# Rework of the PSUM layout, matmul grouping and save path in the edge-endpoint projection phase (project_ends)

A Trainium2 kernel in raw Bass, reviewed for correctness before it was run.

## The reference

~~~python
import numpy as np
import jax
import jax.numpy as jnp
def _softmax(x, axis=-1):
    return jax.nn.softmax(x, axis=axis)
def _gelu(x):
    return jax.nn.gelu(x, approximate=True)
def _silu(x):
    return jax.nn.silu(x)
def _sigmoid(x):
    return jax.nn.sigmoid(x)
def _layernorm(x, axis=-1, eps=1e-05):
    m = jnp.mean(x, axis=axis, keepdims=True)
    v = jnp.var(x, axis=axis, keepdims=True)
    return (x - m) / jnp.sqrt(v + eps)
def _scatter_add(tgt, idx, src, axis=0):
    return tgt.at[idx].add(src)
def _segment_sum(src, seg, n):
    return jax.ops.segment_sum(src, seg, n)
kernel_name = 'mk_gnn_preln_d4_gnn_r64_2df694'
def setup_inputs(seed: int=0):
    np.random.seed(seed)
    _w = jnp.asarray
    def _rec_inputs():
        import jax
        import jax.numpy as jnp
        _gk = jax.random.key(seed)
        x = -0.000202 + 1 * jax.random.normal(jax.random.fold_in(_gk, 1), (50000, 128), jnp.float32)
        src = jax.random.randint(jax.random.fold_in(_gk, 2), (12500,), 0, 50000, jnp.int32)
        dst = jnp.minimum((50000 * jax.random.uniform(jax.random.fold_in(_gk, 3), (12500,)) ** 2.0).astype(jnp.int32), 49999)
        _o = jnp.argsort(dst, stable=True)
        src = src[_o]
        dst = dst[_o]
        edge_attr_128 = 5.93493e-05 + 1.00006 * jax.random.normal(jax.random.fold_in(_gk, 12), (12500, 128), jnp.float32)
        return (x, src, dst, edge_attr_128)
    x, src, dst, edge_attr_128 = _rec_inputs()
    def _L0_gnn_setup():
        import jax, jax.numpy as jnp
        import numpy as np
        N_NODES = 50000
        N_EDGES = 25000
        IN_DIM = 128
        HEADS = 4
        OUT_DIM = 32
        LEAKY_SLOPE = 0.2
        BETA = 0.5
        C = 1.2
        key = jax.random.key(seed)
        k1, k2, k3, k4, k5, k6 = jax.random.split(key, 6)
        x = jax.random.normal(k1, (N_NODES, IN_DIM), dtype=jnp.float32)
        edge_index = jax.random.randint(k2, (2, N_EDGES), 0, N_NODES, dtype=jnp.int64)
        glorot = 1.0 / np.sqrt(IN_DIM)
        W = jax.random.uniform(k3, (IN_DIM, HEADS * OUT_DIM), jnp.float32, -glorot, glorot)
        att_src = jax.random.uniform(k4, (HEADS, OUT_DIM), jnp.float32, -glorot, glorot)
        att_dst = jax.random.uniform(k5, (HEADS, OUT_DIM), jnp.float32, -glorot, glorot)
        bias = jnp.zeros((HEADS * OUT_DIM,), jnp.float32)
        return {'x': x, 'edge_index': edge_index, 'W': W, 'att_src': att_src, 'att_dst': att_dst, 'bias': bias}
    _L0_gnn_all = _L0_gnn_setup()
    _L0_gnn_in = {k: v for k, v in _L0_gnn_all.items() if k in ('W', 'att_src', 'att_dst', 'bias')}
    del _L0_gnn_all
    def _L1_gnn_setup():
        import jax, jax.numpy as jnp
        import numpy as np
        N_NODES = 50000
        N_EDGES = 9375
        HIDDEN = 128
        N_GRAPHS = 32
        key = jax.random.key(seed)
        ks = jax.random.split(key, 8)
        x = jax.random.normal(ks[0], (N_NODES, HIDDEN), dtype=jnp.float32)
        edge_index = jax.random.randint(ks[1], (2, N_EDGES), 0, N_NODES, dtype=jnp.int64)
        edge_attr = jax.random.normal(ks[2], (N_EDGES, HIDDEN), dtype=jnp.float32)
        u = jax.random.normal(ks[3], (N_GRAPHS, HIDDEN), dtype=jnp.float32)
        batch = jax.random.randint(ks[4], (N_NODES,), 0, N_GRAPHS, dtype=jnp.int64)
        s1 = 1.0 / np.sqrt(2 * HIDDEN)
        s2 = 1.0 / np.sqrt(HIDDEN)
        W1 = jax.random.uniform(ks[5], (2 * HIDDEN, HIDDEN), jnp.float32, -s1, s1)
        b1 = jnp.zeros((HIDDEN,), jnp.float32)
        W2 = jax.random.uniform(ks[6], (HIDDEN, HIDDEN), jnp.float32, -s2, s2)
        b2 = jnp.zeros((HIDDEN,), jnp.float32)
        return {'x': x, 'edge_index': edge_index, 'edge_attr': edge_attr, 'u': u, 'batch': batch, 'W1': W1, 'b1': b1, 'W2': W2, 'b2': b2}
    _L1_gnn_all = _L1_gnn_setup()
    _L1_gnn_in = {k: v for k, v in _L1_gnn_all.items() if k in ('u', 'W1', 'b1', 'W2', 'b2')}
    del _L1_gnn_all
    def _L2_gnn_setup():
        import jax, jax.numpy as jnp
        import numpy as np
        N_NODES = 100000
        N_EDGES = 25000
        IN_CH = 128
        OUT_CH = 128
        key = jax.random.key(seed)
        k1, k2, k3, k4 = jax.random.split(key, 4)
        x = jax.random.normal(k1, (N_NODES, IN_CH), dtype=jnp.float32)
        edge_index = jax.random.randint(k2, (2, N_EDGES), 0, N_NODES, dtype=jnp.int64)
        bound = 1.0 / np.sqrt(IN_CH)
        W = jax.random.uniform(k3, (OUT_CH, IN_CH), minval=-bound, maxval=bound, dtype=jnp.float32)
        b = jax.random.uniform(k4, (OUT_CH,), minval=-bound, maxval=bound, dtype=jnp.float32)
        return {'x': x, 'edge_index': edge_index, 'W': W, 'b': b}
    _L2_gnn_all = _L2_gnn_setup()
    _L2_gnn_in = {k: v for k, v in _L2_gnn_all.items() if k in ('W', 'b')}
    del _L2_gnn_all
    def _L3_gnn_setup():
        import jax, jax.numpy as jnp
        import numpy as np
        N = 50000
        E = 12500
        IN_DIM = 128
        HID = 64
        HEADS = 4
        OUT_DIM = 128
        def _gat_conv(x, src, dst, W, a_src, a_dst, bias, heads, out_ch):
            n = x.shape[0]
            h = (x @ W).reshape(n, heads, out_ch)
            alpha_s = jnp.einsum('nhc,hc->nh', h, a_src)
            alpha_d = jnp.einsum('nhc,hc->nh', h, a_dst)
            e = jax.nn.leaky_relu(alpha_s[src] + alpha_d[dst], 0.2)
            m = jax.ops.segment_max(e, dst, num_segments=n)
            m = jnp.where(jnp.isfinite(m), m, 0.0)
            ex = jnp.exp(e - m[dst])
            denom = jax.ops.segment_sum(ex, dst, num_segments=n)
            alpha = ex / denom[dst]
            out = jax.ops.segment_sum(alpha[:, :, None] * h[src], dst, num_segments=n)
            return out.reshape(n, heads * out_ch) + bias
        key = jax.random.key(seed)
        ks = jax.random.split(key, 12)
        s = lambda fan: 1.0 / np.sqrt(fan)
        return {'features': jax.random.normal(ks[0], (N, IN_DIM), jnp.float32), 'edge_index': jax.random.randint(ks[1], (2, E), 0, N, jnp.int64), 'W1': jax.random.normal(ks[2], (IN_DIM, HEADS * HID), jnp.float32) * s(IN_DIM), 'att_src1': jax.random.normal(ks[3], (HEADS, HID), jnp.float32) * s(HID), 'att_dst1': jax.random.normal(ks[4], (HEADS, HID), jnp.float32) * s(HID), 'bias1': jnp.zeros((HEADS * HID,), jnp.float32), 'W2': jax.random.normal(ks[5], (HEADS * HID, OUT_DIM), jnp.float32) * s(HEADS * HID), 'att_src2': jax.random.normal(ks[6], (1, OUT_DIM), jnp.float32) * s(OUT_DIM), 'att_dst2': jax.random.normal(ks[7], (1, OUT_DIM), jnp.float32) * s(OUT_DIM), 'bias2': jnp.zeros((OUT_DIM,), jnp.float32)}
    _L3_gnn_all = _L3_gnn_setup()
    _L3_gnn_in = {k: v for k, v in _L3_gnn_all.items() if k in ('W1', 'att_src1', 'att_dst1', 'bias1', 'W2', 'att_src2', 'att_dst2', 'bias2')}
    del _L3_gnn_all
    return {'x': x, 'src': src, 'dst': dst, 'edge_attr_128': edge_attr_128, 'L0_gnn_W': _L0_gnn_in['W'], 'L0_gnn_att_src': _L0_gnn_in['att_src'], 'L0_gnn_att_dst': _L0_gnn_in['att_dst'], 'L0_gnn_bias': _L0_gnn_in['bias'], 'L1_gnn_u': _L1_gnn_in['u'], 'L1_gnn_W1': _L1_gnn_in['W1'], 'L1_gnn_b1': _L1_gnn_in['b1'], 'L1_gnn_W2': _L1_gnn_in['W2'], 'L1_gnn_b2': _L1_gnn_in['b2'], 'L2_gnn_W': _L2_gnn_in['W'], 'L2_gnn_b': _L2_gnn_in['b'], 'L3_gnn_W1': _L3_gnn_in['W1'], 'L3_gnn_att_src1': _L3_gnn_in['att_src1'], 'L3_gnn_att_dst1': _L3_gnn_in['att_dst1'], 'L3_gnn_bias1': _L3_gnn_in['bias1'], 'L3_gnn_W2': _L3_gnn_in['W2'], 'L3_gnn_att_src2': _L3_gnn_in['att_src2'], 'L3_gnn_att_dst2': _L3_gnn_in['att_dst2'], 'L3_gnn_bias2': _L3_gnn_in['bias2']}
def reference(x, src, dst, edge_attr_128, L0_gnn_W, L0_gnn_att_src, L0_gnn_att_dst, L0_gnn_bias, L1_gnn_u, L1_gnn_W1, L1_gnn_b1, L1_gnn_W2, L1_gnn_b2, L2_gnn_W, L2_gnn_b, L3_gnn_W1, L3_gnn_att_src1, L3_gnn_att_dst1, L3_gnn_bias1, L3_gnn_W2, L3_gnn_att_src2, L3_gnn_att_dst2, L3_gnn_bias2):
    import jax
    import jax.numpy as jnp
    def _L0_gnn_ref(x, edge_index, W, att_src, att_dst, bias):
        import jax, jax.numpy as jnp
        import numpy as np
        N_NODES = 50000
        N_EDGES = 25000
        IN_DIM = 128
        HEADS = 4
        OUT_DIM = 32
        LEAKY_SLOPE = 0.2
        BETA = 0.5
        C = 1.2
        N = x.shape[0]
        H, D = att_src.shape
        loop = jnp.arange(N, dtype=edge_index.dtype)
        src = jnp.concatenate([edge_index[0], loop])
        dst = jnp.concatenate([edge_index[1], loop])
        xp = (x @ W).reshape(N, H, D)
        a_src = jnp.einsum('nhd,hd->nh', xp, att_src)
        a_dst = jnp.einsum('nhd,hd->nh', xp, att_dst)
        alpha = jax.nn.leaky_relu(a_src[src] + a_dst[dst], LEAKY_SLOPE)
        amax = jax.ops.segment_max(alpha, dst, num_segments=N)
        e = jnp.exp(alpha - amax[dst])
        denom = jax.ops.segment_sum(e, dst, num_segments=N)
        w = e / (denom[dst] + 1e-16)
        msg = xp[src] * w[:, :, None]
        out = jax.ops.segment_sum(msg, dst, num_segments=N).reshape(N, H * D)
        z = out + bias
        return BETA * z + (C - BETA) * (z * jax.nn.sigmoid(z))
    def _L1_gnn_ref(x, edge_index, edge_attr, u, batch, W1, b1, W2, b2):
        import jax, jax.numpy as jnp
        import numpy as np
        N_NODES = 50000
        N_EDGES = 9375
        HIDDEN = 128
        N_GRAPHS = 32
        col = edge_index[1]
        agg = jax.ops.segment_sum(edge_attr, col, num_segments=x.shape[0])
        combined = jnp.concatenate([x, agg], axis=1)
        h = jax.nn.relu(combined @ W1 + b1)
        return h @ W2 + b2
    def _L2_gnn_ref(x, edge_index, W, b):
        import jax, jax.numpy as jnp
        import numpy as np
        N_NODES = 100000
        N_EDGES = 25000
        IN_CH = 128
        OUT_CH = 128
        n = x.shape[0]
        src, dst = (edge_index[0], edge_index[1])
        agg = jax.ops.segment_sum(x[src], dst, num_segments=n)
        ones_e = jnp.ones((edge_index.shape[1],), dtype=x.dtype)
        neighbor_count = jax.ops.segment_sum(ones_e, dst, num_segments=n)
        neighbor_count = jnp.maximum(neighbor_count, 1.0)[:, None]
        agg = (x + agg) / (1.0 + neighbor_count)
        out = agg @ W.T + b
        return jax.nn.leaky_relu(out, negative_slope=0.2)
    def _L3_gnn_ref(features, edge_index, W1, att_src1, att_dst1, bias1, W2, att_src2, att_dst2, bias2):
        import jax, jax.numpy as jnp
        import numpy as np
        N = 50000
        E = 12500
        IN_DIM = 128
        HID = 64
        HEADS = 4
        OUT_DIM = 128
        def _gat_conv(x, src, dst, W, a_src, a_dst, bias, heads, out_ch):
            n = x.shape[0]
            h = (x @ W).reshape(n, heads, out_ch)
            alpha_s = jnp.einsum('nhc,hc->nh', h, a_src)
            alpha_d = jnp.einsum('nhc,hc->nh', h, a_dst)
            e = jax.nn.leaky_relu(alpha_s[src] + alpha_d[dst], 0.2)
            m = jax.ops.segment_max(e, dst, num_segments=n)
            m = jnp.where(jnp.isfinite(m), m, 0.0)
            ex = jnp.exp(e - m[dst])
            denom = jax.ops.segment_sum(ex, dst, num_segments=n)
            alpha = ex / denom[dst]
            out = jax.ops.segment_sum(alpha[:, :, None] * h[src], dst, num_segments=n)
            return out.reshape(n, heads * out_ch) + bias
        n = features.shape[0]
        loops = jnp.arange(n, dtype=edge_index.dtype)
        src = jnp.concatenate([edge_index[0], loops])
        dst = jnp.concatenate([edge_index[1], loops])
        act = lambda v: jax.nn.leaky_relu(v, 0.2)
        x = _gat_conv(features, src, dst, W1, att_src1, att_dst1, bias1, HEADS, HID)
        x = act(x)
        x = _gat_conv(x, src, dst, W2, att_src2, att_dst2, bias2, 1, OUT_DIM)
        x = act(x)
        return x + features
    edge_index = jnp.stack([src, dst])
    batch0 = jnp.zeros((50000,), jnp.int32)
    h = jnp.maximum(_layernorm(x, axis=-1), 0.0)
    x = x + _L0_gnn_ref(h, edge_index, L0_gnn_W, L0_gnn_att_src, L0_gnn_att_dst, L0_gnn_bias)
    h = jnp.maximum(_layernorm(x, axis=-1), 0.0)
    x = x + _L1_gnn_ref(h, edge_index, edge_attr_128, L1_gnn_u, batch0, L1_gnn_W1, L1_gnn_b1, L1_gnn_W2, L1_gnn_b2)
    h = jnp.maximum(_layernorm(x, axis=-1), 0.0)
    x = x + _L2_gnn_ref(h, edge_index, L2_gnn_W, L2_gnn_b)
    h = jnp.maximum(_layernorm(x, axis=-1), 0.0)
    x = x + _L3_gnn_ref(h, edge_index, L3_gnn_W1, L3_gnn_att_src1, L3_gnn_att_dst1, L3_gnn_bias1, L3_gnn_W2, L3_gnn_att_src2, L3_gnn_att_dst2, L3_gnn_bias2)
    return x
_drawn_inputs = setup_inputs
def setup_inputs(seed=0):
    import zlib
    import numpy as np
    out = dict(_drawn_inputs(seed))
    spreads = {'L0_gnn_bias': (0.0, 0.1),
     'L1_gnn_b1': (0.0, 0.1),
     'L1_gnn_b2': (0.0, 0.1),
     'L3_gnn_bias1': (0.0, 0.281),
     'L3_gnn_bias2': (0.0, 0.1)}
    factors = {'L0_gnn_att_src': 8.0,
     'L0_gnn_att_dst': 57.467,
     'L3_gnn_att_src1': 22.556,
     'L3_gnn_att_dst1': 64.0,
     'L3_gnn_att_src2': 25.527,
     'L3_gnn_att_dst2': 64.0}
    for name, (base, spread) in spreads.items():
        noise = np.random.default_rng([zlib.crc32(name.encode()), seed]).standard_normal(out[name].shape)
        drawn = base * np.exp(spread * noise) if base else spread * noise
        out[name] = jnp.asarray(drawn.astype(out[name].dtype))
    for name, factor in factors.items():
        out[name] = (out[name] * factor).astype(out[name].dtype)
    return out
~~~

## The kernel before

This version passed the check below.

Parts that the change does not touch are left out, as marked.

~~~python
from contextlib import ExitStack
import concourse.bass as bass
from concourse import mybir
F32 = mybir.dt.float32
I32 = mybir.dt.int32
ALU = mybir.AluOpType
ACT = mybir.ActivationFunctionType
AX = mybir.AxisListType.X
P = 128
D = 128
TG = 4
NS = 4
GROUP = P * TG
EPS = 1e-5
SLOPE = 0.2
BIG = 1e30
def past(eng, sem, value):
    if isinstance(value, int) and value <= 0:
        return
    eng.wait_ge(sem, value)
class Chain:
    def __init__(self, eng, sem):
# ... lines 23 to 38 left out
def alone(eng):
    eng.nop(nofuse=True)
def run_slots(eng, chain, units, order, ns=NS):
    lags = [lag for _, lag in order]
    chain = chain or Chain(eng, None)
# ... lines 44 to 92 left out
def load_weights(nc, ctx, a):
    w = Net()
    def sb(name, shape, dt=F32):
        return ctx.enter_context(nc.sbuf_tensor(name, shape, dt))
# ... lines 97 to 118 left out
    with ExitStack() as tmp:
        att = [tmp.enter_context(nc.sbuf_tensor(f"att{k}", [P, n], F32))
               for k, n in enumerate((D, D, C3 * P, C3 * P, D, D))]
        prod = tmp.enter_context(nc.sbuf_tensor("prod", [P, 8, C3 * P], F32))
        w2t = tmp.enter_context(nc.psum_tensor("w2t", [P, D], F32))
        loaded = tmp.enter_context(nc.semaphore("weights_loaded"))
        ident_step = tmp.enter_context(nc.semaphore("ident_step"))
        prod_ready = tmp.enter_context(nc.semaphore("prod_ready"))
        w2_turned = tmp.enter_context(nc.semaphore("w2_turned"))
# ... lines 128 to 148 left out
        def _(pool):
            pool.memset(w.half[:, :], -0.5)
            pool.memset(w.ones[:, :], 1.0)
            pool.memset(w.ident[:, :], 0.0).then_inc(ident_step, 1)
            pool.wait_ge(ident_step, 1)
            pool.affine_select(out=w.ident[:, :], in_=w.ident[:, :], compare_op=ALU.not_equal, fill=1.0,
                               base=0, pattern=[[-1, P]], channel_multiplier=1).then_inc(ident_step, 1)
        @block.tensor
        def _(pe):
            pe.wait_ge(ident_step, 2)
            pe.wait_ge(loaded, 16 * len(loads))
            pe.transpose(w2t[:, :], w.w2raw[:, :], w.ident[:, :]).then_inc(w2_turned, 1)
        @block.vector
        def _(dve):
            dve.wait_ge(loaded, 16 * len(loads))
            folds = [(w.w0[:, 0:D], att[0][:, :], H0, w.w0[:, D:D + H0]),
                     (w.w0[:, 0:D], att[1][:, :], H0, w.w0[:, D + H0:D + 2 * H0]),
# ... lines 166 to 170 left out
            for n, (weight, row, heads, out) in enumerate(folds):
                width = weight.shape[1]
                dve.tensor_tensor(prod[:, n, 0:width], weight, row, ALU.mult).then_inc(prod_ready, 1)
            for n, (weight, row, heads, out) in enumerate(folds):
                width = weight.shape[1]
# ... lines 176 to 180 left out
def dense_pass(nc, w, x_dram, tables, out_dram):
    t2_dram, t3_dram, t4_dram = tables
    N = x_dram.shape[0]
# ... lines 184 to 188 left out
    with ExitStack() as ctx:
        def sb(name, shape, dt=F32):
            return [ctx.enter_context(nc.sbuf_tensor(f"d_{name}{s}", shape, dt)) for s in range(NS)]
        def pb(name, shape):
            return [ctx.enter_context(nc.psum_tensor(f"d_{name}{s}", shape, F32)) for s in range(NS)]
        def sem(name):
            return ctx.enter_context(nc.semaphore("d_" + name))
        def banks(pa):
            return pa[:, :, :].rearrange("p t n -> p (t n)").rearrange("p (b t n) -> p b t n", b=2, t=TG)
        X = sb("x", [P, TG, D])
# ... lines 199 to 202 left out
        XH = sb("xh", [P, TG, D])
        OUT = sb("out", [P, TG, D])
        H = sb("h", [P, TG, D])
        HT = sb("ht", [P, TG, P])
# ... lines 207 to 214 left out
        G = sb("g", [P, TG, D + 2])
        Z4 = sb("z4", [P, TG, D])
        L4 = sb("l4", [P, TG, D])
        ST = [sb(f"st{k}", [P, TG, 6]) for k in range(4)]
        MV = [sb(f"mv{k}", [P, TG, 2]) for k in range(4)]
        VE = [sb(f"ve{k}", [P, TG]) for k in range(4)]
        RS = [sb(f"rs{k}", [P, TG]) for k in range(4)]
        NM = [sb(f"nm{k}", [P, TG]) for k in range(4)]
        PA = pb("pa", [P, TG, 2 * D])
        PT = [banks(pa)[:, 0] for pa in PA]
        PB = [banks(pa)[:, 1] for pa in PA]
# ... lines 226 to 254 left out
        def _(sp):
# ... lines 256 to 267 left out
            for stored in (x2_stored, x3_stored, g_stored, out_stored):
                for s in range(NS):
                    sp.wait_ge(stored[s], 16 * len(range(s, groups, NS)))
        @block.gpsimd
        def _(pool):
# ... lines 273 to 300 left out
        def _(act):
            chain = Chain(act, None)
            def turn(k):
                def stage(u, s, r):
                    act.wait_ge(turned[k], u + 1)
                    act.activation(HT[s][:, :, :], PT[s][:, :, :], ACT.Copy).then_inc(ht_ready[k], 1)
                return stage
            def norm(k):
# ... lines 309 to 320 left out
            def z1(u, s, r):
                act.wait_ge(mm1_done, u + 1)
                act.activation(Z1T[s][:, :, :], PB[s][:, :, :], ACT.Relu, bias=w.b1[:, 0:1]).then_inc(z1_ready, 1)
            def c1(u, s, r):
                act.wait_ge(mm3_done, u + 1)
# ... lines 326 to 329 left out
            def g(u, s, r):
                act.wait_ge(mm4_done, u + 1)
                past(act, g_stored[s], 16 * r)
                past(act, z4_ready, u + 1 - NS)
                act.activation(G[s][:, :, :], PA[s][:, :, 0:D + 2], ACT.Copy).then_inc(g_ready, 1)
            run_slots(act, chain, groups, [
                (turn(1), 1), (c1, 3), (z1, 1), (norm(0), 0), (turn(0), 0), (norm(3), 2), (g, 3), (s0, 0),
                (norm(2), 1), (turn(3), 2), (turn(2), 1), (norm(1), 0)])
        @block.tensor
        def _(pe):
            chain = Chain(pe, None)
            def turn(k):
# ... lines 342 to 348 left out
                return stage
            def mm(k, weight, acc, done):
                def stage(u, s, r):
                    pe.wait_ge(ht_ready[k], u + 1)
                    for j in range(TG):
                        last = pe.matmul(acc[s][:, j, :], HT[s][:, j, :], weight, start=True, stop=True)
                    last.then_inc(done, 1)
                return stage
            def mm1(u, s, r):
                pe.wait_ge(ht_ready[1], u + 1)
                pe.matmul(PB[s][:, :, :], w.w1x[:, :], HT[s][:, :, :], start=True, stop=True).then_inc(mm1_done, 1)
            def mm1b(u, s, r):
                pe.wait_ge(z1_ready, u + 1)
# ... lines 362 to 364 left out
            def mm3(u, s, r):
                pe.wait_ge(ht_ready[3], u + 1)
                pa = PA[s][:, :, :].rearrange("p t n -> p (t n)").rearrange("p (c n) -> p c n", c=C3)
                for c in range(C3):
# ... lines 369 to 383 left out
        def _(dve):
# ... lines 385 to 417 left out
            def x2(u, s, r):
# ... lines 419 to 421 left out
                past(dve, x3_ready, u + 1 - NS)
                dve.tensor_tensor(X2[s][:, :, :], PT[s][:, :, :], X1B[s][:, :, :], ALU.add).then_inc(x2_ready, 1)
            def z2(u, s, r):
                dve.wait_ge(mm2_done, u + 1)
# ... lines 426 to 445 left out
class Phase:
    def __init__(self, nc, name, ns=NS):
        self.ns = ns
        self.nc, self.name, self.ctx, self.sems = nc, name, ExitStack(), []
    def sb(self, name, shape, dt=F32):
        return self.ctx.enter_context(self.nc.sbuf_tensor(f"{self.name}_{name}", shape, dt))
# ... lines 452 to 455 left out
    def pbs(self, name, shape):
        return [self.ctx.enter_context(self.nc.psum_tensor(f"{self.name}_{name}{s}", shape, F32)) for s in range(self.ns)]
    def stream_sems(self, name):
        return [self.sem(f"{name}{s}") for s in range(self.ns)]
    def pb2(self, name, shape):
        return [self.ctx.enter_context(self.nc.psum_tensor(f"{self.name}_{name}{s}", shape, F32)) for s in range(2)]
    def sem(self, name):
        self.sems.append(self.nc.alloc_semaphore(f"{self.name}_{name}"))
# ... lines 464 to 484 left out
def load_edges(nc, ctx, w, a):
    e = Edges()
    E = a["dst"].shape[0]
    R = max(r for r in range(1, P + 1) if E % r == 0 and (E // r) % TG == 0)
    T = E // R
    assert (T // TG) >= 4
    e.R, e.T, e.units = R, T, T // TG
    def sb(name, shape, dt=F32):
        return ctx.enter_context(nc.sbuf_tensor("e_" + name, shape, dt))
# ... lines 494 to 509 left out
    DX = ph.sb("dx", [R, T + 2], I32)
    DF = ph.sb("df", [R, T + 2])
    CONTN = ph.sb("contn", [R, T])
    TRAIL = ph.sb("trail", [R, T])
    ROWF = ph.sb("rowf", [R, T])
    SAME = ph.sb("same", [R, len(e.shifts), T])
    ONES = ph.sb("ones", [R, T])
    CNT = ph.sb("cnt", [R, T])
    HEADS = ph.sb("heads", [R, R])
    TAILS = ph.sb("tails", [R, R])
    EF = ph.sb("ef", [R, R])
    HB, TB = ph.pb2("pm", [R, R])
    CC = ph.ctx.enter_context(nc.psum_tensor("mask_cc", [R, 1], F32))
# ... lines 523 to 526 left out
    with nc.Block() as block, nc.allow_non_contiguous_dma("one index per partition"):
# ... lines 528 to 545 left out
        def _(pe):
            pe.wait_ge(mats_ready, 2)
            pe.transpose(HB[:, :], HEADS[:, :], w.ident[0:R, 0:R]).then_inc(turned, 1)
            pe.transpose(TB[:, :], TAILS[:, :], w.ident[0:R, 0:R]).then_inc(turned, 1)
            pe.wait_ge(tri_ready, 2)
            pe.wait_ge(cnt_ready, 1)
            pe.matmul(CC[:, :], e.carry[:, :], CNT[:, T - 1:T], start=True, stop=True).then_inc(cnt_carried, 1)
        @block.vector
        def _(dve):
# ... lines 555 to 596 left out
def edge_softmax(nc, w, e, name, H, as_src, as_self, ad_self, eps, out, spread):
    R, T = e.R, e.T
    ph = Phase(nc, name)
    A = ph.sb("a", [R, H, T])
    AS = ph.sb("as", [R, H, T])
    L = ph.sb("l", [R, H, T])
    LS = ph.sb("ls", [R, H, T])
    F = ph.sb("f", [R, H, T])
    B = ph.sb("b", [R, H, T])
    FAR = ph.sb("far", [R, 2 * H, T])
    OWN = ph.sb("own", [R, 2 * H, T])
    ENDS = ph.sb("ends", [R, 2, H, R])
    PICK = ph.sb("pick", [R, 2, H, R])
    CM = ph.sb("cm", [R, 2, H])
    DEN = ph.sb("den", [R, H, T])
    DT = ph.sb("dt", [R, H])
    PE_ENDS = [ph.ctx.enter_context(nc.psum_tensor(f"{name}_pe{d}", [R, H, P], F32)) for d in range(2)]
    PE_OWN = [ph.ctx.enter_context(nc.psum_tensor(f"{name}_po{d}", [R, H, P], F32)) for d in range(2)]
    PD = ph.ctx.enter_context(nc.psum_tensor(f"{name}_pd", [R, H], F32))
# ... lines 616 to 620 left out
    with nc.Block() as block:
        @block.tensor
        def _(pe):
# ... lines 624 to 634 left out
            pe.wait_ge(tails_ready, 1)
            pe.matmul(PD[:, :], e.carry[:, :], DT[:, :], start=True, stop=True).then_inc(tails_carried, 1)
        @block.scalar
        def _(act):
# ... lines 639 to 642 left out
        def _(dve):
# ... lines 644 to 648 left out
            def from_slot_on(m, heads_):
                for k, shift in enumerate(e.shifts):
                    n = T - shift
                    link(dve.tensor_tensor(FAR[:, 0:heads_, 0:n], m[:, :, shift:T],
# ... lines 653 to 686 left out
            from_slot_on(B, H)
            for d, (m, t) in enumerate(((F, T - 1), (B, 0))):
                for h in range(H):
                    dve.tensor_copy(ENDS[:, d, h, :], m[:, h, t:t + 1].to_broadcast([R, R])).then_inc(ends_ready, 1)
            dve.wait_ge(ends_turned, 1)
            for d, pen in enumerate((e.penf, e.penb)):
                last = dve.tensor_tensor(PICK[:, d, :, :], PE_ENDS[d][:, :, 0:R],
                                         pen[:, None, :].to_broadcast([R, H, R]), ALU.add)
# ... lines 695 to 724 left out
def gather_rows(pool, chain, table, index, stage, tile, done, u):
    alone(pool)
    n = chain.add(pool.tensor_copy(stage[:, :], index[:, bass.ds(u * TG, TG)]))
    chain.upto(n)
    alone(pool)
    for j in range(TG):
        pool.indirect_dma_start(out=tile[:, j, :], out_offset=None, in_=table,
                                in_offset=bass.IndirectOffsetOnAxis(ap=stage[:, j:j + 1], axis=0)).then_inc(done, 16)
def scatter_rows(pool, chain, table, index, stage, tile, done, u):
    alone(pool)
    n = chain.add(pool.tensor_copy(stage[:, :], index[:, bass.ds(u * TG, TG)]))
    chain.upto(n)
    alone(pool)
    for j in range(TG):
        pool.indirect_dma_start(out=table, out_offset=bass.IndirectOffsetOnAxis(ap=stage[:, j:j + 1], axis=0),
                                in_=tile[:, j, :], in_offset=None, bounds_check=table.shape[0] - 1,
                                oob_is_err=False).then_inc(done, 16)
def project_ends(nc, w, e, name, source_table, keep_dst, weight, main, att, normed):
    R, units = e.R, e.units
    ph = Phase(nc, name)
    XG, H = (ph.sbs(n, [R, 2, TG, D]) for n in ("xg", "h"))
    IDX = ph.sbs("idx", [R, 2, TG], I32)
    HT = ph.sbs("ht", [P, 2, TG, P])
    ST, MV, VE, RS = (ph.sbs(n, [R, 2 * TG] + d) for n, d in (("st", [6]), ("mv", [2]), ("ve", []), ("rs", [])))
    NM = ph.sbs("nm", [R, TG])
    PT = ph.pb2("pt", [P, 2, TG, P]) * 2
    PATT = ph.pb2("patt", [R, len(att), TG, 8]) * 2
    gathered_src, gathered_dst = ph.stream_sems("gathered_src"), ph.stream_sems("gathered_dst")
    kept = ph.stream_sems("kept")
    pool_step, dve_step = ph.sem("pool_step"), ph.sem("dve_step")
    stats_ready, rstd_ready, shift_ready, src_ready, dst_ready, turned, ht_ready, mm_done, saved = (
        ph.sem(n) for n in ("stats_ready", "rstd_ready", "shift_ready", "src_ready", "dst_ready", "turned",
                            "ht_ready", "mm_done", "saved"))
    def product(s, side, columns):
        if columns.stop - columns.start == D:
            return PT[s][0:R, side]
        return PT[s][0:R].rearrange("p b t n -> p (b t n)").rearrange("p (t n) -> p t n", t=TG)
    with nc.Block() as block:
        @block.sync
        def _(sp):
            def keep(u, s, r):
                sp.wait_ge(gathered_dst[s], 16 * TG * (r + 1))
                sp.dma_start(tiles(e.x, u), XG[s][:, 1]).then_inc(kept[s], 16)
            def load(u, s, r):
                past(sp, dst_ready, u + 1 - NS)
                sp.dma_start(XG[s][:, 1], tiles(e.x, u)).then_inc(gathered_dst[s], 16)
            run_slots(sp, None, units, [(keep, 1)] if keep_dst else [(load, -1)])
            if keep_dst:
                wait_streams(sp, kept, units, 16)
        @block.gpsimd
        def _(pool):
            chain = Chain(pool, pool_step)
            def gather_src(u, s, r):
                past(pool, src_ready, u + 1 - NS)
                gather_rows(pool, chain, source_table, e.src, IDX[s][:, 0], XG[s][:, 0], gathered_src[s], u)
            def gather_dst(u, s, r):
                past(pool, dst_ready, u + 1 - NS)
                past(pool, kept[s], 16 * r)
                gather_rows(pool, chain, source_table, e.dst, IDX[s][:, 1], XG[s][:, 1], gathered_dst[s], u)
            def rstd(u, s, r):
                pool.wait_ge(stats_ready, u + 1)
                layer_rstd(chain, MV[s], VE[s][:, :], RS[s][:, :], w.half[0:R, :]).then_inc(rstd_ready, 1)
            run_slots(pool, chain, units, [(gather_src, 0)] + ([(gather_dst, 0)] if keep_dst else [])
                      + [(rstd, normed - 1)])
        @block.scalar
        def _(act):
            def norm(u, s, r):
                act.wait_ge(shift_ready, u + 1)
                past(act, turned, u + 1 - NS)
                norm_rows(act, H[s][:, 0], XG[s][:, 0], RS[s], NM[s]).then_inc(src_ready, 1)
            def turn(u, s, r):
                act.wait_ge(turned, u + 1)
                for side in (0, 1):
                    last = act.activation(HT[s][:, side, :, 0:R], PT[s][:, side, :, 0:R], ACT.Relu)
                last.then_inc(ht_ready, 1)
            def save(u, s, r):
                act.wait_ge(mm_done, u + 1)
                alone(act)
                for k, (side, columns, out) in enumerate(att):
                    act.activation(out[:, bass.ds(u * TG, TG), :],
                                          PATT[s][:, k, :, 0:columns.stop - columns.start], ACT.Copy)
                for side, columns, out in main:
                    last = act.activation(out[:, bass.ds(u * TG, TG), :], product(s, side, columns), ACT.Copy)
                last.then_inc(saved, 1)
            run_slots(act, None, units, [(norm, normed), (save, normed + 1), (turn, normed)])
        @block.tensor
        def _(pe):
            def turn(u, s, r):
                pe.wait_ge(src_ready, u + 1)
                pe.wait_ge(dst_ready, u + 1)
                past(pe, saved, u + 1 - 2)
                for side in (0, 1):
                    for j in range(TG):
                        last = pe.transpose(PT[s][:, side, j, 0:R], H[s][:, side, j, :], w.ident[0:R, 0:R])
                last.then_inc(turned, 1)
            def mm(u, s, r):
                pe.wait_ge(ht_ready, u + 1)
                for side, columns, out in main:
                    for j in range(TG):
                        pe.matmul(product(s, side, columns)[:, j, :], HT[s][:, side, j, 0:R], weight[:, columns],
                                  start=True, stop=True)
                for k, (side, columns, out) in enumerate(att):
                    for j in range(TG):
                        last = pe.matmul(PATT[s][:, k, j, 0:columns.stop - columns.start], HT[s][:, side, j, 0:R],
                                         weight[:, columns], start=True, stop=True)
                last.then_inc(mm_done, 1)
            run_slots(pe, None, units, [(mm, normed + 1), (turn, normed)])
        @block.vector
        def _(dve):
            chain = Chain(dve, dve_step)
            def stats(u, s, r):
                dve.wait_ge(gathered_src[s], 16 * TG * (r + 1))
                dve.wait_ge(gathered_dst[s], (16 * TG if keep_dst else 16) * (r + 1))
                alone(dve)
                layer_stats(chain, XG[s][:, :, :, :].rearrange("p b t n -> p (b t) n"), ST[s], MV[s], 2 * TG)\
                    .then_inc(stats_ready, 1)
            def shift(u, s, r):
                dve.wait_ge(rstd_ready, u + 1)
                layer_shift(dve, NM[s], MV[s][:, 0:TG], RS[s][:, 0:TG]).then_inc(shift_ready, 1)
            def norm(u, s, r):
                dve.wait_ge(rstd_ready, u + 1)
                past(dve, turned, u + 1 - NS)
                layer_norm(chain, XG[s][:, 1], MV[s][:, TG:2 * TG], RS[s][:, TG:2 * TG], H[s][:, 1], TG)\
                    .then_inc(dst_ready, 1)
            run_slots(dve, chain, units, [(shift, normed), (norm, normed), (stats, 1)])
    ph.end()
def per_head(ap, u, d):
    v = ap[:, :, bass.ds(u * TG, TG)].rearrange("p h t -> p t h")
    return v[:, :, :, None].to_broadcast([v.shape[0], TG, ap.shape[1], d])
def heads(ap, h):
    return ap.rearrange("p t (h d) -> p t h d", h=h)
def tiles(ap, u):
    return ap[:, bass.ds(u * TG, TG)]
def sum_runs(nc, w, e, name, msg, H, sm, carried):
    R, units = e.R, e.units
    width = carried.shape[1]
    ph = Phase(nc, name)
    M = ph.sb2("m", [R, TG, width])
    RUN = ph.sb2("run", [R, TG, width])
    CS = ph.sb2("cs", [R, TG])
    PC = ph.ctx.enter_context(nc.psum_tensor(f"{name}_pc", [R, width], F32))
    step, run_ready, stored, tail_done = (ph.sem(n) for n in ("dve_step", "run_ready", "stored", "tail_done"))
    last_run = RUN[(units - 1) % 2][:, TG - 1, :]
    with nc.Block() as block:
        @block.vector
        def _(dve):
            chain = Chain(dve, step)
            chain.add(dve.memset(RUN[1][:, TG - 1, :], 0.0))
            def body(i, streams):
                for s in streams:
# ... lines 875 to 878 left out
                    n = chain.add(dve.tensor_tensor(heads(M[s][:, :, :], H), heads(tiles(msg, u), H),
                                                    per_head(sm.w, u, width // H), ALU.mult))
                    past(dve, stored, u - 1)
                    for j in range(TG):
# ... lines 883 to 892 left out
        def _(act):
            def body(i, streams):
                for s in streams:
                    act.wait_ge(run_ready, 2 * i + s + 1)
                    alone(act)
                    act.activation(tiles(msg, 2 * i + s), RUN[s][:, :, :], ACT.Copy).then_inc(stored, 1)
            run_units(act, None, units, body)
            act.wait_ge(tail_done, 1)
            act.activation(carried[:, :], PC[:, :], ACT.Copy)
        @block.tensor
        def _(pe):
            pe.wait_ge(run_ready, units)
            pe.matmul(PC[:, :], e.carry[:, :], last_run, start=True, stop=True).then_inc(tail_done, 1)
    ph.end()
def sum_layer0(nc, w, e, name, xps, xpd, edge_attr, sm, carried0, carried1):
    R, units, H = e.R, e.units, w.H0
    ph = Phase(nc, name)
    M = ph.sb2("m", [R, TG, D])
    RUN = ph.sb2("run", [R, TG, D])
    EA = ph.sb2("ea", [R, TG, D])
    ER = ph.sb2("er", [R, TG, D])
    CS = ph.sb2("cs", [R, TG])
    A = ph.sb2("a", [R, TG, D])
    B = ph.sb2("b", [R, TG, D])
    PC = ph.pb2("pc", [R, D])
# ... lines 918 to 923 left out
    with nc.Block() as block:
        @block.sync
        def _(sp):
            def body(i, streams):
                for s in streams:
                    u = 2 * i + s
                    past(sp, er_ready, u - 1)
                    sp.dma_start(EA[s][:, :, :], ea[:, bass.ds(u * TG, TG), :]).then_inc(ea_loaded[s], 16)
            run_units(sp, None, units, body)
        @block.gpsimd
# ... lines 934 to 947 left out
        def _(act):
            def body(i, streams):
                for s in streams:
# ... lines 951 to 953 left out
                    alone(act)
                    act.activation(tiles(xpd, u), ER[s][:, :, :], ACT.Copy).then_inc(er_stored, 1)
            run_units(act, None, units, body)
            act.wait_ge(tail_done, 1)
# ... lines 958 to 960 left out
        def _(pe):
            pe.wait_ge(run_ready, units)
            pe.wait_ge(er_ready, units)
            pe.matmul(PC[0][:, :], e.carry[:, :], RUN[odd][:, TG - 1, :], start=True, stop=True)
            pe.matmul(PC[1][:, :], e.carry[:, :], ER[odd][:, TG - 1, :], start=True, stop=True).then_inc(tail_done, 1)
        @block.vector
        def _(dve):
# ... lines 968 to 1001 left out
def destination_moves(sp, units, dram, tile_in, loaded, load_after, tile_out=None, ready=None, kept=None, lag=0):
# ... lines 1003 to 1012 left out
    if ready is not None:
        for s in range(NS):
            sp.wait_ge(kept[s], 16 * len(range(s, units, NS)))
def add_carried(dve, chain, out, run, carried, lead, lead_at, u):
    alone(dve)
# ... lines 1018 to 1028 left out
def wait_streams(eng, sems, units, each):
    for s, sem in enumerate(sems):
        eng.wait_ge(sem, each * len(range(s, units, len(sems))))
def layers01(nc, w, e, name, out0, agg1, sm, carried0, carried1, table):
    R, units, H = e.R, e.units, w.H0
# ... lines 1034 to 1036 left out
    HT, AT = (ph.sbs(n, [P, TG, P]) for n in ("ht", "at"))
    IDX, LEAD = ph.sbs("idx", [R, TG], I32), ph.sbs("lead", [R, TG])
    ST, MV, VE, RS, NM = (ph.sbs(n, [R, TG] + d) for n, d in (
        ("st", [6]), ("mv", [2]), ("ve", []), ("rs", []), ("nm", [])))
    PH, PG = (ph.pbs(n, [P, TG, P]) for n in ("ph", "pg"))
# ... lines 1042 to 1048 left out
    with nc.Block() as block:
# ... lines 1050 to 1065 left out
        def _(act):
# ... lines 1067 to 1075 left out
            def turn(u, s, r):
                act.wait_ge(turned, u + 1)
                act.activation(HT[s][:, :, 0:R], PH[s][:, :, 0:R], ACT.Copy)
                act.activation(AT[s][:, :, 0:R], PG[s][:, :, 0:R], ACT.Copy).then_inc(ht_ready, 1)
            def z1(u, s, r):
                act.wait_ge(mm1_done, u + 1)
                act.activation(HT[s][:, :, 0:R], PH[s][:, :, 0:R], ACT.Relu, bias=w.b1[:, 0:1]).then_inc(z1_ready, 1)
            run_slots(act, None, units, [(norm, 2), (turn, 2), (s0, 0), (z1, 2)])
        @block.tensor
        def _(pe):
# ... lines 1086 to 1094 left out
            def mm1(u, s, r):
                pe.wait_ge(ht_ready, u + 1)
                pe.matmul(PH[s][:, :, 0:R], w.w1x[:, :], HT[s][:, :, 0:R], start=True, stop=False)
                pe.matmul(PH[s][:, :, 0:R], w.w1e[:, :], AT[s][:, :, 0:R], start=False, stop=True)\
# ... lines 1099 to 1146 left out
def gather_norm(nc, w, e, name, table, out, carried):
    R, units = e.R, e.units
    ph = Phase(nc, name)
    XG, HN, HR, RUN = (ph.sb2(n, [R, TG, D]) for n in ("xg", "h", "hr", "run"))
    IDX = ph.sb2("idx", [R, TG], I32)
    CS = ph.sb2("cs", [R, TG])
    ST, MV, VE, RS = ph.sb2("st", [R, TG, 6]), ph.sb2("mv", [R, TG, 2]), ph.sb2("ve", [R, TG]), ph.sb2("rs", [R, TG])
    PC = ph.ctx.enter_context(nc.psum_tensor(f"{name}_pc", [R, D], F32))
# ... lines 1155 to 1158 left out
    with nc.Block() as block:
# ... lines 1160 to 1176 left out
        def _(act):
            def body(i, streams):
                for s in streams:
                    act.wait_ge(h_ready, 2 * i + s + 1)
                    past(act, run_ready, 2 * i + s - 1)
                    act.activation(HR[s][:, :, :], HN[s][:, :, :], ACT.Relu).then_inc(hr_ready, 1)
                for s in streams:
                    act.wait_ge(run_ready, 2 * i + s + 1)
                    alone(act)
                    act.activation(tiles(out, 2 * i + s), RUN[s][:, :, :], ACT.Copy).then_inc(stored, 1)
            run_units(act, None, units, body)
            act.wait_ge(tail_done, 1)
# ... lines 1189 to 1225 left out
def layer2(nc, w, e, name, run, carried, table):
# ... lines 1227 to 1229 left out
    HT = ph.sbs("ht", [P, TG, P])
    IDX, LEAD = ph.sbs("idx", [R, TG], I32), ph.sbs("lead", [R, TG])
    ST, MV, VE, RS, NM = (ph.sbs(n, [R, TG] + d) for n, d in (
        ("st", [6]), ("mv", [2]), ("ve", []), ("rs", []), ("nm", [])))
    PT, PB = (ph.pbs(n, [P, TG, P]) for n in ("pt", "pb"))
# ... lines 1235 to 1239 left out
    with nc.Block() as block:
# ... lines 1241 to 1256 left out
        def _(act):
# ... lines 1258 to 1261 left out
            def turn(u, s, r):
                act.wait_ge(turned, u + 1)
                act.activation(HT[s][:, :, 0:R], PT[s][:, :, 0:R], ACT.Copy).then_inc(ht_ready, 1)
            def z2(u, s, r):
                act.wait_ge(mm_done, u + 1)
                past(act, scattered[s], 16 * TG * r)
                past(act, kept[s], 16 * r)
                act.activation(X3[s][:, :, :], PB[s][0:R, :, 0:D], ACT.Copy).then_inc(z2_ready, 1)
            run_slots(act, None, units, [(turn, 1), (z2, 2), (norm, 0)])
        @block.tensor
        def _(pe):
# ... lines 1273 to 1278 left out
            def mm(u, s, r):
                pe.wait_ge(ht_ready, u + 1)
                past(pe, z2_ready, u + 1 - NS)
                bias_rows(pe, w, R, PB[s][0:R, :, 0:D], w.b2)
# ... lines 1283 to 1315 left out
def layer3_first(nc, w, e, name, run, own, sm, carried, table):
# ... lines 1317 to 1319 left out
    X, HN = (ph.sbs(n, [R, TG, D]) for n in ("x", "h"))
    V, SELF = (ph.sbs(n, [R, TG, W3]) for n in ("v", "self"))
    G = ph.sbs("g", [R, TG, D + 2])
    VT = ph.sbs("vt", [P, C3, TG, P])
    HT = [vt[:, 0] for vt in VT]
    IDX, LEAD = ph.sbs("idx", [R, TG], I32), ph.sbs("lead", [R, TG])
    ST, MV, VE, RS, NM = (ph.sbs(n, [R, TG] + d) for n, d in (
        ("st", [6]), ("mv", [2]), ("ve", []), ("rs", []), ("nm", [])))
    PA = ph.pbs("pa", [P, TG, W3])
# ... lines 1329 to 1336 left out
    with nc.Block() as block:
# ... lines 1338 to 1356 left out
        def _(act):
# ... lines 1358 to 1362 left out
            def turn(u, s, r):
                act.wait_ge(turned, u + 1)
                act.activation(HT[s][:, :, 0:R], halves(PA[s])[:, 0, :, 0:R], ACT.Copy).then_inc(ht_ready, 1)
            def turn_v(u, s, r):
                act.wait_ge(v_turned, u + 1)
# ... lines 1368 to 1371 left out
            def g(u, s, r):
                act.wait_ge(mm4_done, u + 1)
                past(act, scattered[s], 16 * TG * r)
                act.activation(G[s][:, :, :], PA[s][0:R, :, 0:D + 2], ACT.Copy).then_inc(g_ready, 1)
                act.wait_ge(g_ready, u + 1)
                alone(act)
                act.activation(tiles(own, u), G[s][:, :, :], ACT.Copy).then_inc(g_kept, 1)
            run_slots(act, None, units, [(turn, 1), (turn_v, 3), (g, 4), (norm, 0)])
        @block.tensor
        def _(pe):
# ... lines 1382 to 1387 left out
            def mm3(u, s, r):
                pe.wait_ge(ht_ready, u + 1)
                for j in range(TG):
                    last = pe.matmul(PA[s][0:R, j, :], HT[s][:, j, 0:R], w.w3[:, 0:W3], start=True, stop=True)
# ... lines 1392 to 1412 left out
        def _(dve):
# ... lines 1414 to 1420 left out
            def edge_part(u, s, r):
# ... lines 1422 to 1425 left out
                dve.tensor_tensor(heads(V[s][:, :, :], H), heads(V[s][:, :, :], H),
                                  per_head(sm.rd, u, W3 // H), ALU.mult).then_inc(v_ready, 1)
            def own_part(u, s, r):
                dve.wait_ge(mm_done, u + 1)
                alone(dve)
                dve.tensor_tensor(heads(SELF[s][:, :, :], H), heads(PA[s][0:R, :, :], H),
                                  per_head(sm.ws, u, W3 // H), ALU.mult).then_inc(self_ready, 1)
            def leaky(u, s, r):
                dve.wait_ge(vt_ready, u + 1)
# ... lines 1435 to 1438 left out
def gather_last(nc, w, e, name, table, out):
    R, units = e.R, e.units
    ph = Phase(nc, name)
    XG = ph.sb2("xg", [R, TG, D + 2])
    IDX = ph.sb2("idx", [R, TG], I32)
    gathered = ph.sem2("gathered")
    pool_step, stored = ph.sem("pool_step"), ph.sem("stored")
    with nc.Block() as block:
# ... lines 1447 to 1456 left out
        def _(act):
            def body(i, streams):
                for s in streams:
                    act.wait_ge(gathered[s], 16 * TG * (i + 1))
                    alone(act)
                    act.activation(tiles(out, 2 * i + s), XG[s][:, :, :], ACT.Copy).then_inc(stored, 1)
            run_units(act, None, units, body)
    ph.end()
def layer3_second(nc, w, e, name, run, own, sm, carried, out_dram):
    R, units = e.R, e.units
    ph = Phase(nc, name)
    X, V, SELF, Y, OUT = (ph.sbs(n, [R, TG, D]) for n in ("x", "v", "self", "y", "out"))
    IDX, LEAD = ph.sbs("idx", [R, TG], I32), ph.sbs("lead", [R, TG])
# ... lines 1470 to 1516 left out
class Weights:
    def __init__(self, nc, ctx, name, e, H):
        self.w, self.ws, self.rd, self.lrd = (
            ctx.enter_context(nc.sbuf_tensor(f"{name}_{n}", [e.R, H, e.T], F32)) for n in ("w", "ws", "rd", "lrd"))
def sparse_pass(nc, ctx, w, a, tables, out_dram):
    t2, t3, t4 = tables
    e = load_edges(nc, ctx, w, a)
    R, T = e.R, e.T
    e.x = nc.dram_tensor("dst_rows", (R, T, D), F32).ap()
    H0, H3, W3 = w.H0, w.H3, w.C3 * P
    ns = D + H0
    big = ctx.enter_context(nc.sbuf_tensor("big", [R, T, max(ns + D + 2 * H0, W3 + H3, 2 * (D + 2))], F32))
    al = ctx.enter_context(nc.sbuf_tensor("al", [R, T, 2 * H3], F32))
    c0 = ctx.enter_context(nc.sbuf_tensor("c0", [R, D], F32))
    c1 = ctx.enter_context(nc.sbuf_tensor("c1", [R, D], F32))
    c3 = ctx.enter_context(nc.sbuf_tensor("c3", [R, W3], F32))
    sm4 = Weights(nc, ctx, "sm4", e, max(H0, H3))
    sm1 = sm4_as(sm4, 1)
    src0, dst0 = big[:, :, 0:ns], big[:, :, ns:ns + D + 2 * H0]
    project_ends(nc, w, e, "p0", a["x"], True, w.w0,
                 [(0, slice(0, D), src0[:, :, 0:D]), (1, slice(0, D), dst0[:, :, 0:D])],
                 [(0, slice(D, D + H0), src0[:, :, D:D + H0]),
                  (1, slice(D, D + 2 * H0), dst0[:, :, D:D + 2 * H0])],
                 2)
    edge_softmax(nc, w, e, "q0", H0, src0[:, :, D:D + H0], dst0[:, :, D:D + H0], dst0[:, :, D + H0:D + 2 * H0],
                 1e-16, sm4, False)
    sum_layer0(nc, w, e, "s0", src0[:, :, 0:D], dst0[:, :, 0:D], a["edge_attr_128"], sm4, c0, c1)
    layers01(nc, w, e, "l01", src0[:, :, 0:D], dst0[:, :, 0:D], sm4, c0, c1, t2)
    gather_norm(nc, w, e, "g2", t2, big[:, :, 0:D], c0)
    layer2(nc, w, e, "l2", big[:, :, 0:D], c0, t3)
    src3 = big[:, :, 0:W3 + H3]
    project_ends(nc, w, e, "p3", t3, False, w.w3,
                 [(0, slice(0, W3), src3[:, :, 0:W3])],
                 [(0, slice(W3, W3 + H3), src3[:, :, W3:W3 + H3]), (1, slice(W3, W3 + 2 * H3), al[:, :, :])],
                 3)
    edge_softmax(nc, w, e, "q3", H3, src3[:, :, W3:W3 + H3], al[:, :, 0:H3], al[:, :, H3:2 * H3], 0.0, sm4, True)
    sum_runs(nc, w, e, "s3", src3[:, :, 0:W3], H3, sm4, c3)
    own = big[:, :, 0:D + 2]
    layer3_first(nc, w, e, "l3", src3[:, :, 0:W3], own, sm4, c3, t4)
    src4 = big[:, :, D + 2:2 * (D + 2)]
    gather_last(nc, w, e, "g4", t4, src4)
    edge_softmax(nc, w, e, "q4", 1, src4[:, :, D:D + 1], own[:, :, D:D + 1], own[:, :, D + 1:D + 2], 0.0, sm1, True)
    sum_runs(nc, w, e, "s4", src4[:, :, 0:D], 1, sm1, c0)
    layer3_second(nc, w, e, "l4", src4[:, :, 0:D], own, sm1, c0, out_dram)
class sm4_as:
    def __init__(self, sm, H):
        self.w, self.ws, self.rd, self.lrd = (t[:, 0:H, :] for t in (sm.w, sm.ws, sm.rd, sm.lrd))
def gnn_kernel(nc, a, out):
    N = a["x"].shape[0]
    with ExitStack() as ctx:
        t2 = nc.dram_tensor("t2", (N, D), F32).ap()
        t3 = nc.dram_tensor("t3", (N, D), F32).ap()
        t4 = nc.dram_tensor("t4", (N, D + 2), F32).ap()
        w = load_weights(nc, ctx, a)
        dense_pass(nc, w, a["x"], (t2, t3, t4), out)
        sparse_pass(nc, ctx, w, a, (t2, t3, t4), out)
_INS = ['x', 'src', 'dst', 'edge_attr_128', 'L0_gnn_W', 'L0_gnn_att_src', 'L0_gnn_att_dst', 'L0_gnn_bias',
        'L1_gnn_W1', 'L1_gnn_b1', 'L1_gnn_W2', 'L1_gnn_b2', 'L2_gnn_W', 'L2_gnn_b', 'L3_gnn_W1',
        'L3_gnn_att_src1', 'L3_gnn_att_dst1', 'L3_gnn_bias1', 'L3_gnn_W2', 'L3_gnn_att_src2',
        'L3_gnn_att_dst2', 'L3_gnn_bias2']
def kernel(**inputs):
# ... lines 1578 to 1580 left out
    from concourse.bass_utils import run_bass_kernel_spmd as _run
    nc = _bacc.Bacc("TRN2", target_bir_lowering=False, num_devices=1)
    arrays, args = {}, {}
    for name in _INS:
        a = _np.ascontiguousarray(inputs[name])
        arrays[f"in_{name}_dram"] = a
        args[name] = nc.dram_tensor(f"in_{name}_dram", a.shape, _mybir.dt.from_np(a.dtype), kind="ExternalInput").ap()
    out = nc.dram_tensor("out_0_dram", inputs["x"].shape, _mybir.dt.float32, kind="ExternalOutput").ap()
# ... lines 1589 to 1592 left out
~~~

## The change

The phase gathers the endpoint rows of each edge, normalises them, transposes them and projects them with the layer weights. Each side's main product and attention columns now come from one matmul per tile over a joined weight slice, and one activation per side copies them out, in place of separate `main` and `att` products. The projections get their own PSUM tensors `PW`, with rows padded to a power of two so that no output crosses a bank. The transposes keep a single buffer `PT`, freed as soon as the ScalarE copy into `HT` is done.

~~~diff
--- before.py
+++ after.py
@@ -738,28 +738,26 @@
     for j in range(TG):
         pool.indirect_dma_start(out=table, out_offset=bass.IndirectOffsetOnAxis(ap=stage[:, j:j + 1], axis=0),
                                 in_=tile[:, j, :], in_offset=None, bounds_check=table.shape[0] - 1,
                                 oob_is_err=False).then_inc(done, 16)
-def project_ends(nc, w, e, name, source_table, keep_dst, weight, main, att, normed):
+def project_ends(nc, w, e, name, source_table, keep_dst, weights, outs, normed):
     R, units = e.R, e.units
     ph = Phase(nc, name)
     XG, H = (ph.sbs(n, [R, 2, TG, D]) for n in ("xg", "h"))
     IDX = ph.sbs("idx", [R, 2, TG], I32)
     HT = ph.sbs("ht", [P, 2, TG, P])
     ST, MV, VE, RS = (ph.sbs(n, [R, 2 * TG] + d) for n, d in (("st", [6]), ("mv", [2]), ("ve", []), ("rs", [])))
     NM = ph.sbs("nm", [R, TG])
-    PT = ph.pb2("pt", [P, 2, TG, P]) * 2
-    PATT = ph.pb2("patt", [R, len(att), TG, 8]) * 2
+    widths = [weight.shape[1] for weight in weights]
+    PT = ph.ctx.enter_context(nc.psum_tensor(f"{name}_pt", [P, 2, TG, P], F32))
+    PW = [ph.ctx.enter_context(nc.psum_tensor(
+        f"{name}_pw{side}", [R, TG, 1 << (width - 1).bit_length()], F32)) for side, width in enumerate(widths)]
     gathered_src, gathered_dst = ph.stream_sems("gathered_src"), ph.stream_sems("gathered_dst")
     kept = ph.stream_sems("kept")
     pool_step, dve_step = ph.sem("pool_step"), ph.sem("dve_step")
     stats_ready, rstd_ready, shift_ready, src_ready, dst_ready, turned, ht_ready, mm_done, saved = (
         ph.sem(n) for n in ("stats_ready", "rstd_ready", "shift_ready", "src_ready", "dst_ready", "turned",
                             "ht_ready", "mm_done", "saved"))
-    def product(s, side, columns):
-        if columns.stop - columns.start == D:
-            return PT[s][0:R, side]
-        return PT[s][0:R].rearrange("p b t n -> p (b t n)").rearrange("p (t n) -> p t n", t=TG)
     with nc.Block() as block:
         @block.sync
         def _(sp):
             def keep(u, s, r):
@@ -794,40 +792,35 @@
                 norm_rows(act, H[s][:, 0], XG[s][:, 0], RS[s], NM[s]).then_inc(src_ready, 1)
             def turn(u, s, r):
                 act.wait_ge(turned, u + 1)
                 for side in (0, 1):
-                    last = act.activation(HT[s][:, side, :, 0:R], PT[s][:, side, :, 0:R], ACT.Relu)
+                    last = act.activation(HT[s][:, side, :, 0:R], PT[:, side, :, 0:R], ACT.Relu)
                 last.then_inc(ht_ready, 1)
             def save(u, s, r):
                 act.wait_ge(mm_done, u + 1)
                 alone(act)
-                for k, (side, columns, out) in enumerate(att):
-                    act.activation(out[:, bass.ds(u * TG, TG), :],
-                                          PATT[s][:, k, :, 0:columns.stop - columns.start], ACT.Copy)
-                for side, columns, out in main:
-                    last = act.activation(out[:, bass.ds(u * TG, TG), :], product(s, side, columns), ACT.Copy)
+                for side in (0, 1):
+                    last = act.activation(outs[side][:, bass.ds(u * TG, TG), :], PW[side][:, :, 0:widths[side]],
+                                          ACT.Copy)
                 last.then_inc(saved, 1)
             run_slots(act, None, units, [(norm, normed), (save, normed + 1), (turn, normed)])
         @block.tensor
         def _(pe):
             def turn(u, s, r):
                 pe.wait_ge(src_ready, u + 1)
                 pe.wait_ge(dst_ready, u + 1)
-                past(pe, saved, u + 1 - 2)
+                past(pe, ht_ready, u)
                 for side in (0, 1):
                     for j in range(TG):
-                        last = pe.transpose(PT[s][:, side, j, 0:R], H[s][:, side, j, :], w.ident[0:R, 0:R])
+                        last = pe.transpose(PT[:, side, j, 0:R], H[s][:, side, j, :], w.ident[0:R, 0:R])
                 last.then_inc(turned, 1)
             def mm(u, s, r):
                 pe.wait_ge(ht_ready, u + 1)
-                for side, columns, out in main:
+                past(pe, saved, u)
+                for side in (0, 1):
                     for j in range(TG):
-                        pe.matmul(product(s, side, columns)[:, j, :], HT[s][:, side, j, 0:R], weight[:, columns],
-                                  start=True, stop=True)
-                for k, (side, columns, out) in enumerate(att):
-                    for j in range(TG):
-                        last = pe.matmul(PATT[s][:, k, j, 0:columns.stop - columns.start], HT[s][:, side, j, 0:R],
-                                         weight[:, columns], start=True, stop=True)
+                        last = pe.matmul(PW[side][:, j, 0:widths[side]], HT[s][:, side, j, 0:R], weights[side],
+                                         start=True, stop=True)
                 last.then_inc(mm_done, 1)
             run_slots(pe, None, units, [(mm, normed + 1), (turn, normed)])
         @block.vector
         def _(dve):
@@ -1532,24 +1525,18 @@
     c3 = ctx.enter_context(nc.sbuf_tensor("c3", [R, W3], F32))
     sm4 = Weights(nc, ctx, "sm4", e, max(H0, H3))
     sm1 = sm4_as(sm4, 1)
     src0, dst0 = big[:, :, 0:ns], big[:, :, ns:ns + D + 2 * H0]
-    project_ends(nc, w, e, "p0", a["x"], True, w.w0,
-                 [(0, slice(0, D), src0[:, :, 0:D]), (1, slice(0, D), dst0[:, :, 0:D])],
-                 [(0, slice(D, D + H0), src0[:, :, D:D + H0]),
-                  (1, slice(D, D + 2 * H0), dst0[:, :, D:D + 2 * H0])],
-                 2)
+    project_ends(nc, w, e, "p0", a["x"], True, (w.w0[:, 0:ns], w.w0[:, :]), (src0, dst0), 2)
     edge_softmax(nc, w, e, "q0", H0, src0[:, :, D:D + H0], dst0[:, :, D:D + H0], dst0[:, :, D + H0:D + 2 * H0],
                  1e-16, sm4, False)
     sum_layer0(nc, w, e, "s0", src0[:, :, 0:D], dst0[:, :, 0:D], a["edge_attr_128"], sm4, c0, c1)
     layers01(nc, w, e, "l01", src0[:, :, 0:D], dst0[:, :, 0:D], sm4, c0, c1, t2)
     gather_norm(nc, w, e, "g2", t2, big[:, :, 0:D], c0)
     layer2(nc, w, e, "l2", big[:, :, 0:D], c0, t3)
     src3 = big[:, :, 0:W3 + H3]
-    project_ends(nc, w, e, "p3", t3, False, w.w3,
-                 [(0, slice(0, W3), src3[:, :, 0:W3])],
-                 [(0, slice(W3, W3 + H3), src3[:, :, W3:W3 + H3]), (1, slice(W3, W3 + 2 * H3), al[:, :, :])],
-                 3)
+    project_ends(nc, w, e, "p3", t3, False, (w.w3[:, 0:W3 + H3], w.w3[:, W3:W3 + 2 * H3]),
+                 (src3, al[:, :, :]), 3)
     edge_softmax(nc, w, e, "q3", H3, src3[:, :, W3:W3 + H3], al[:, :, 0:H3], al[:, :, H3:2 * H3], 0.0, sm4, True)
     sum_runs(nc, w, e, "s3", src3[:, :, 0:W3], H3, sm4, c3)
     own = big[:, :, 0:D + 2]
     layer3_first(nc, w, e, "l3", src3[:, :, 0:W3], own, sm4, c3, t4)
~~~

## The check

The check is the build for the chip, then a run in the instruction-level simulator with its race detector on. The run must end, and the outputs must be finite and agree with the reference within bounds. The ways it can end:

A. it passes
B. a data race: two accesses to the same memory (SBUF, PSUM or DRAM) that nothing orders, a PSUM bank conflict among them
C. a semaphore race: a wait that different increments can meet, or an increment or clear that is not ordered with a wait and can change what the wait sees
D. deadlock or hang: instructions wait on each other for ever, whether the build finds the cycle, the simulator stops, or the run times out
E. NaN or inf turns up in an output or on the way
F. wrong values: finite, but they differ from the reference by more than the check allows
G. a read of memory that was never written or still holds another tile's data, or an access out of bounds
H. the build refuses the kernel: no space, an operand or instruction that the hardware rules do not allow, or a check of the builder such as low-precision accumulation
I. the chip stops the program with an error

## The review, before the run

Sizes: E = 12500 gives R = 125, T = 100 and 25 units. H0 = H3 = 4, W3 = 256 and `ns` = 132.

**PSUM space and bank crossing (least trusted).**
- `PT` is 2·4·128·4 = 4096 bytes, two banks.
- In p0 the widths are 132 and 136. Both round to 256, so each `PW` takes 4096 bytes, for six banks in all. Each output starts on a 1 KiB boundary, so two fit in a bank and none crosses.
- In p3 the widths are 260 and 8. `1 << (259).bit_length()` is 512, so `PW[0]` is 8192 bytes, one bank per tile. `PW[1]` is 128 bytes. That is 2 + 4 + 1 = 7 banks of 8.
- No PSUM tensor should outlive earlier phases: layers01 alone takes eight single-bank tensors (`PH, PG`), and it runs between p0 and p3.
- The allocation order leaves `PT`, `PW[0]` and `PW[1]` in disjoint banks.

**PT, single buffer.** PE turn(u) writes it and ScalarE turn(u) reads it. Reuse is ordered by `past(pe, ht_ready, u)`, which requires turns 0..u-1 to be copied. The increment rides on the second side's activation. The earlier version relied on the same in-order completion on ScalarE for `HT`.

**PW, single buffer.** PE mm(u) writes it and ScalarE save(u) reads it after `act.wait_ge(mm_done, u + 1)`. Reuse is ordered by `past(pe, saved, u)`, so save(u-1) has finished both sides. While ScalarE reads `PW`, PE can only be writing `PT`, which lies in other banks. While ScalarE reads `PT`, the next PE write to `PT` or `PW` waits on `ht_ready`. No bank conflict remains.

**HT[s].** ScalarE turn(u) overwrites what mm(u-4) read. save(u-1), earlier in the same ScalarE slot, has already waited for `mm_done` ≥ u. Safe.

**Deadlock.** Counting slots from `normed`, PE slot k runs mm(k-1), turn(k). ScalarE slot k runs norm(k), save(k-1), turn(k).
- mm(k-1) needs turn(k-1) and save(k-2), both in ScalarE slot k-1.
- PE turn(k) needs ScalarE norm(k), which precedes save(k-1), plus `ht_ready` ≥ k from slot k-1.
- save(k-1) needs mm(k-1), the first thing in PE slot k.
- ScalarE turn(k) needs PE turn(k).

There is no cycle. At u = 0 both new waits are skipped by the integer test in `past`. The tail slot runs mm(24) and save(24).

**Semaphores.** `ht_ready`, `saved`, `mm_done` and `turned` each get one increment per unit from one engine and only rise. No new semaphores are added. Inside the loop the new wait values are plain `u` where neighbours use `u + 1`, the same kind of expression.

**Columns.**
- `w.w0[:, 0:ns]` is features plus source attention and lands in `src0`, width 132.
- `w.w0[:, :]` must be 136 wide to match `dst0`. Its allocation is among the omitted lines, but the folds fill exactly up to `D + 2 * H0`.
- `w.w3[:, 0:W3 + H3]` matches `src3` at 260, and `w.w3[:, W3:W3 + 2 * H3]` matches `al` at 8. These reproduce the old slices.

**Hardware rules.**
- A 260-column fp32 output is under the 512-column bank limit that the Trainium skill's PSUM page states.
- The four-bank activation read is allowed: the Advanced Engine Details page says one instruction may read several PSUM banks on trn2. Two-bank reads were already used.
- Several `start=True, stop=True` groups share a bank in p0. Each is a single matmul, so the second clears only written bits, not the first one's data. The old code did the same.

**Uninitialised reads.** ScalarE reads only `0:R` of `PT` and `0:widths[side]` of `PW`, all written by the preceding PE stage. The padding is never read.

**Numerics.** The same dot products run over the same 128 rows in fp32; only the column grouping differs.

**Leftovers.** `product`, `main`, `att` and `PATT` have no remaining uses in the phase, and both callers pass the new arguments.

Chances: A 91%, B 2%, C 1%, D 1%, E 0.5%, F 1%, G 0.5%, H 2.5%, I 0.5%.

Forecast: A.

## The result

The version passed the check.

## Why

The check passed. No earlier try or reduced run is shown, so the reasons below come from the code and nothing here was tested by removal.

**PSUM space.** The sizes are R = 125, T = 100 and 25 units.
- In p0 the widths 132 and 136 both round to 256. `PT` and the two `PW` tensors take two banks each, six in all.
- In p3 the widths 260 and 8 give four banks plus 128 bytes. With `PT` that is six full banks and part of a seventh.

In p3, one buffer each of `PT` and `PW[0]` is what makes this fit. A second copy of `PT` beside `PW[0]` would already fill all 16 KiB per partition and leave nothing for `PW[1]` (not run).

**Bank crossing.** `1 << (width - 1).bit_length()` keeps every tile inside one bank. With rows left at 132 floats, tile j = 3 would cover floats 396 to 527 and cross the edge at 512. With rows of 260, tile j = 1 would cross it. The Trainium skill's PSUM page limits one matmul output to one bank.

**Reuse of `PT`.** ScalarE turn(u-1) reads it before PE turn(u) writes it again. `past(pe, ht_ready, u)` orders that. In the PE slot order `[(mm, normed + 1), (turn, normed)]`, mm(u-1) has already waited for `ht_ready` at u, so the new wait repeats an ordering already in force. The slip `u + 1` would hang at the first unit: PE turn(u) would wait for the ScalarE copy, which itself waits for `turned` at u + 1 (not run).

**Reuse of `PW`.** ScalarE save(u-1) reads it before PE mm(u) writes it. `past(pe, saved, u)` orders that. ScalarE runs save(u-1) before turn(u), and mm(u) waits for turn(u) through `ht_ready`, so in-order completion on ScalarE gives the same order. That second protection would vanish if save were placed after turn in the ScalarE list; the `saved` wait would then carry the order alone. A wait on `saved` at u + 1 would be a cycle, since save(u) waits for mm(u).

**Bank conflicts.** While PE writes `PT` for the next unit, ScalarE may read `PW`, which lies in other banks. While PE writes `PW` in mm(u), save(u) still waits on `mm_done`.

**`HT`.** It keeps its slots. ScalarE turn(u) overwrites what mm(u-4) read, and save(u-1), earlier in the same slot, has waited for `mm_done` at u.

**Values.** Each weight slice is the union of the old main and attention slices for that side, or the attention slice alone for the second side of p3. The outputs are `src0`, `dst0`, `src3` and `al`, with matching widths 132, 136, 260 and 8. Every product is still one `start=True, stop=True` matmul over 128 rows, so a later group in the same bank clears only written-bits, never finished data. Reads stop at `widths[side]`, so the padding is never read.

**Not settled.** The pass does not say which of the doubled orderings the race detector relied on, nor whether the new shape is faster. Most of the body of `run_slots`, which decides how the trips run, is left out, as is the allocator's placement, so those parts rest on the pass.

## On a chip

By the skill's PSUM page, two engines in one bank and quadrant at once raise an error on the chip and can corrupt data; by the code, semaphores and separate banks keep PE and ScalarE apart here. The four-bank activation read in p3 is allowed by the Advanced Engine Details page. No chip run and no timing is shown.

## The review in hindsight

The forecast was right. The deciding steps were the bank count for both calls (six banks in p0, seven in p3), the bank-crossing check from the rounded row length, and the slot-by-slot walk that showed mm(u) waiting for save(u-1), not save(u).

There are two small gaps. The deadlock walk names ScalarE norm(k) as what PE turn(k) needs, but PE turn also waits on `dst_ready`, which VectorE raises. That leg is harmless: the VectorE stage waits on `rstd_ready` and on `turned` four units back, and no VectorE or GpSimd stage of the phase waits on `ht_ready`, `saved` or `mm_done`.

The review also names just the two new waits as what orders the reuse of `PT` and `PW`. The slot orders already imply both, the second by ScalarE completing in order. Noting this would have closed the race question more firmly and shown which later reordering would make the waits essential.

## What to carry to other kernels

When products are joined into wider matmuls, recompute where every tile of the output starts and ends: padding rows to a power of two, up to 512 fp32, keeps each within a bank when the tensor starts on a bank boundary. Then total the banks for every caller's widths, not just the first.
When a double buffer becomes single, shift the reuse wait by exactly one unit and walk the engines' stage orders to see that the wait names the previous unit. One too many closes a cycle; one too few leaves the reuse to whatever other waits and stage orders happen to give, which may be nothing.
